# A change to a kernel

A Trainium2 kernel in raw Bass. Each change is traced through the code before it is run; then its result is given, and at the end why.

## The inputs

From the reference program:

~~~python
kernel_name = 'mk_dlrm_tower_d1_rec_r8_695d39'
~~~

The reference program's inputs, by name, type and shape:

~~~text
r_dense_features: float32 [2048, 128]
ids: int32 [2048, 26]
tbl_0: float32 [1000, 128]
tbl_1: float32 [1250, 128]
tbl_2: float32 [1250, 128]
tbl_3: float32 [1000, 128]
tbl_4: float32 [12500, 128]
tbl_5: float32 [125000, 128]
tbl_6: float32 [1250, 128]
tbl_7: float32 [12500, 128]
tbl_8: float32 [1250, 128]
tbl_9: float32 [1000, 128]
tbl_10: float32 [1250, 128]
tbl_11: float32 [12500, 128]
tbl_12: float32 [1000, 128]
tbl_13: float32 [12500, 128]
tbl_14: float32 [12500, 128]
tbl_15: float32 [12500, 128]
tbl_16: float32 [1000, 128]
tbl_17: float32 [12500, 128]
tbl_18: float32 [12500, 128]
tbl_19: float32 [1000, 128]
tbl_20: float32 [1250, 128]
tbl_21: float32 [1000, 128]
tbl_22: float32 [1000, 128]
tbl_23: float32 [1000, 128]
tbl_24: float32 [1250, 128]
tbl_25: float32 [1000, 128]
W_top1: float32 [607, 512]
b_top1: float32 [512]
W_top2: float32 [512, 256]
b_top2: float32 [256]
W_top3: float32 [256, 1]
~~~

## The kernel

This version passes the check below.

~~~python
from contextlib import ExitStack
import concourse.bass as bass
from concourse import mybir
BATCH, FIELDS, DIM = 2048, 26, 128
HOT = [0, 3, 9, 12, 16, 19, 21]
COLD = [f for f in range(FIELDS) if f not in HOT]
HOT_SIZE = 1000
HOT_CHUNKS = 8
HOT_ROWS = HOT_SIZE // HOT_CHUNKS
HOT_BUFFERS = 3
ROWS = FIELDS + 1
PLACES = [0] + [f + 1 for f in COLD] + [f + 1 for f in HOT]
COLD_SLOTS = 1 + len(COLD)
PADDED = 32
PAIRS = ROWS * (ROWS - 1) // 2
PAIR_CHUNKS = 3
CHUNK = PAIRS // PAIR_CHUNKS
SUPER = 256
SUPERS = BATCH // SUPER
HALVES = SUPER // 128
QUADS = 4
STATIONARY = (QUADS - 1) * PADDED + ROWS
GROUPS = SUPER // QUADS
GRAM_CHUNK = 8
GRAM_CHUNKS = GROUPS // GRAM_CHUNK
HALF_CHUNKS = GRAM_CHUNKS // HALVES
HIDDEN1, HIDDEN2 = 512, 256
N1, N2 = HIDDEN1 // 128, HIDDEN2 // 128
COLS_PER_BANK = 8
TURNS = (ROWS - 1 + COLS_PER_BANK - 1) // COLS_PER_BANK
HOT_BANKS = [list(range(k, min(k + 2, len(HOT)))) for k in range(0, len(HOT), 2)]
COLD_BANKS = [list(range(k, min(k + 4, COLD_SLOTS))) for k in range(0, COLD_SLOTS, 4)]
N_HOT, N_COLD = len(HOT_BANKS), len(COLD_BANKS)
COLD_TURNS = HALVES * N_COLD
DVE_COLD = COLD_TURNS // 2
ACT_STORES = N_HOT + COLD_TURNS - DVE_COLD
X_BANKS = 2
ALL_BANKS = X_BANKS + 4
def gathers_of(bank):
    return len([slot for slot in COLD_BANKS[bank] if slot > 0])
def columns_of(turn):
    return [c for c in range(turn * COLS_PER_BANK, (turn + 1) * COLS_PER_BANK) if c < ROWS - 1]
def pair_start(col):
    return col * (ROWS - 1) - col * (col - 1) // 2
def pair_order():
    order = []
    for p in range(ROWS):
        for q in range(p + 1, ROWS):
            low, high = sorted((PLACES[p], PLACES[q]))
            order.append(pair_start(low) + high - low - 1)
    return order
def build(nc, dense, ids, hot_ids, tables, w_dense, w_pairs, w_2, b1, b2, w_3, out):
    f32, f32r, i32 = mybir.dt.float32, mybir.dt.float32r, mybir.dt.int32
    ALU, ACT = mybir.AluOpType, mybir.ActivationFunctionType
    ctx = ExitStack()
    def sb(name, shape, dt=f32):
        return ctx.enter_context(nc.sbuf_tensor(name, shape, dt))
    def sem(name):
        return ctx.enter_context(nc.semaphore(name))
    with ctx:
        ident = sb("ident", [128, 128])
        row_number = sb("row_number", [128, HOT_CHUNKS])
        row_number_int = sb("row_number_int", [128, HOT_CHUNKS], i32)
        index = sb("index", [128, HALVES, len(COLD)], i32)
        cold_rows = sb("cold_rows", [128, HALVES, COLD_SLOTS, DIM])
        hot_index = sb("hot_index", [128, len(HOT), SUPER], i32)
        hot_hi = sb("hot_hi", [HOT_ROWS, len(HOT), HOT_CHUNKS, DIM], f32r)
        hot_lo = sb("hot_lo", [HOT_ROWS, len(HOT), HOT_CHUNKS, DIM], f32r)
        onehot = sb("onehot", [HOT_ROWS, HOT_BUFFERS, HOT_CHUNKS, SUPER], f32r)
        x = sb("x", [DIM, GROUPS, QUADS, PADDED])
        gram = sb("gram", [128, ROWS, GROUPS])
        pairs = sb("pairs", [GROUPS, QUADS, PAIRS])
        dense_hi, dense_lo = sb("dense_hi", [DIM, SUPER], f32r), sb("dense_lo", [DIM, SUPER], f32r)
        pairs_hi = sb("pairs_hi", [CHUNK, PAIR_CHUNKS, SUPER], f32r)
        pairs_lo = sb("pairs_lo", [CHUNK, PAIR_CHUNKS, SUPER], f32r)
        hidden = sb("hidden", [128, (N1 + N2) * SUPER])
        h1_hi, h1_lo = sb("h1_hi", [128, N1, SUPER], f32r), sb("h1_lo", [128, N1, SUPER], f32r)
        h2 = sb("h2", [128, N2, SUPER])
        wd_hi, wd_lo = sb("wd_hi", [DIM, HIDDEN1], f32r), sb("wd_lo", [DIM, HIDDEN1], f32r)
        wp_hi = sb("wp_hi", [CHUNK, PAIR_CHUNKS, HIDDEN1], f32r)
        wp_lo = sb("wp_lo", [CHUNK, PAIR_CHUNKS, HIDDEN1], f32r)
        w2_hi, w2_lo = sb("w2_hi", [128, N1, HIDDEN2], f32r), sb("w2_lo", [128, N1, HIDDEN2], f32r)
        w3_sb = sb("w3_sb", [128, N2])
        bias_1 = sb("bias_1", [128, N1])
        bias_2 = sb("bias_2", [128, N2])
        y = sb("y", [128, BATCH // 128])
        table_size = HOT_CHUNKS * DIM
        staged = x[0:HOT_ROWS].rearrange("p j s r -> p (j s r)").rearrange("p (t n) -> p t n", n=table_size)
        wd_staged = hidden[:, 0:2 * HIDDEN1].rearrange("p (t n) -> p t n", t=2)
        wp_staged = hidden[0:CHUNK, 0:PAIR_CHUNKS * HIDDEN1].rearrange("p (c n) -> p c n", c=PAIR_CHUNKS)
        w2_staged = hidden[:, 0:N1 * HIDDEN2].rearrange("p (c n) -> p c n", c=N1)
        h1 = hidden[:, 0:N1 * SUPER].rearrange("p (n b) -> p n b", n=N1)
        ps_x = ctx.enter_context(nc.psum_tensor("ps_x", [128, ALL_BANKS, 512], f32))
        ps_gram = ps_x[:, X_BANKS:ALL_BANKS, :].rearrange("p k (q n) -> p (k q) n", n=128)
        ps_m = ctx.enter_context(nc.psum_tensor("ps_m", [128, 2, 512], f32))
        ids_loaded = [sem(f"ids_loaded_{h}") for h in range(HALVES)]
        dense_loaded = [sem(f"dense_loaded_{h}") for h in range(HALVES)]
        hot_ids_loaded = sem("hot_ids_loaded")
        table_loaded = [sem(f"table_loaded_{t}") for t in range(len(HOT))]
        hi_ready, lo_ready = sem("hi_ready"), sem("lo_ready")
        gathered = [[sem(f"gathered_{h}_{b}") for b in range(N_COLD)] for h in range(HALVES)]
        small_weights_loaded = sem("small_weights_loaded")
        weights_staged = [sem(f"weights_staged_{k}") for k in range(3)]
        wd_summed = sem("wd_summed")
        weights_hi, weights_lo = sem("weights_hi"), sem("weights_lo")
        padding_cleared = sem("padding_cleared")
        cleared = sem("cleared")
        ident_ready = sem("ident_ready")
        numbered = sem("numbered")
        row_number_ready = sem("row_number_ready")
        onehot_ready = sem("onehot_ready")
        hot_read = sem("hot_read")
        cold_turned = sem("cold_turned")
        stored_act, stored_dve = sem("stored_act"), sem("stored_dve")
        dense_split = [sem("dense_split_act"), sem("dense_split_dve")]
        gram_ready = sem("gram_ready")
        gram_stored = sem("gram_stored")
        cols_turned = sem("cols_turned")
        cols_stored = sem("cols_stored")
        pairs_turned = sem("pairs_turned")
        pairs_split = [sem("pairs_split_act"), sem("pairs_split_dve")]
        l1_ready, l2_ready, l3_ready = sem("l1_ready"), sem("l2_ready"), sem("l3_ready")
        h1_stored = sem("h1_stored")
        h1_split = [sem("h1_split_act"), sem("h1_split_dve")]
        h2_stored = sem("h2_stored")
        y_stored = sem("y_stored")
        y_sent = sem("y_sent")
        def cold_stored(m):
            return m // 2 + 1, (m + 1) // 2
        block = ctx.enter_context(nc.Block())
        @block.sync
        def _(sp):
            def load_ids(h, i):
                sp.dma_start(index[:, h, :], ids[:, h, bass.ds(i, 1), :].rearrange("p o f -> p (o f)")
                             ).then_inc(ids_loaded[h], 16)
            def load_dense(h, i):
                sp.dma_start(cold_rows[:, h, 0, :], dense[:, h, bass.ds(i, 1), :].rearrange("p o d -> p (o d)")
                             ).then_inc(dense_loaded[h], 16)
            def load_hot_ids(i):
                src = hot_ids[bass.ds(i, 1), :].rearrange("o n -> (o n)").partition_broadcast(128)
                sp.dma_start(hot_index[:, :, :].rearrange("p t b -> p (t b)"), src).then_inc(hot_ids_loaded, 16)
            load_ids(0, 0)
            for t in range(len(HOT)):
                sp.dma_start(staged[:, t, :], tables[HOT[t]].rearrange("(p c) d -> p (c d)", c=HOT_CHUNKS)
                             ).then_inc(table_loaded[t], 16)
                if t == 0:
                    load_hot_ids(0)
            load_ids(1, 0)
            load_dense(0, 0)
            load_dense(1, 0)
            for dst, src in ((w3_sb[:, :], w_3), (bias_1[:, :], b1), (bias_2[:, :], b2)):
                sp.dma_start(dst, src).then_inc(small_weights_loaded, 16)
            for k, (dst, src) in enumerate(((wd_staged, w_dense), (wp_staged, w_pairs), (w2_staged, w_2))):
                if k:
                    sp.wait_ge(weights_lo, k)
                sp.dma_start(dst, src).then_inc(weights_staged[k], 16)
            with sp.Fori(0, SUPERS - 1) as i:
                sp.wait_ge(onehot_ready, (i + 1) * len(HOT))
                sp.nop(nofuse=True)
                load_hot_ids(i + 1)
                for h in range(HALVES):
                    sp.wait_ge(cold_turned, i * COLD_TURNS + h * N_COLD + 1)
                    sp.nop(nofuse=True)
                    load_dense(h, i + 1)
                    for b in range(N_COLD):
                        sp.wait_ge(gathered[h][b], (i + 1) * gathers_of(b) * 16)
                    sp.nop(nofuse=True)
                    load_ids(h, i + 1)
            sp.wait_ge(y_stored, SUPERS + 1)
            sp.dma_start(out, y[:, :]).then_inc(y_sent, 16)
            sp.wait_ge(y_sent, 16)
        @block.gpsimd
        def _(pool):
            pool.memset(ident[:, :], 0.0).then_inc(cleared, 1)
            pool.iota(row_number_int[:, :], pattern=[[1, HOT_CHUNKS]], base=0,
                      channel_multiplier=HOT_CHUNKS).then_inc(numbered, 1)
            pool.wait_ge(cleared, 1)
            pool.affine_select(out=ident[:, :], in_=ident[:, :], compare_op=ALU.not_equal, fill=1.0,
                               base=0, pattern=[[-1, 128]], channel_multiplier=1).then_inc(ident_ready, 1)
            def gather(i, first):
                for h in range(HALVES):
                    pool.wait_ge(ids_loaded[h], (i + 1) * 16)
                    pool.nop(nofuse=True)
                    for b in range(N_COLD):
                        if not first:
                            pool.wait_ge(cold_turned, i * COLD_TURNS + (h * N_COLD + b + 1 - COLD_TURNS))
                            pool.nop(nofuse=True)
                        for slot in COLD_BANKS[b]:
                            if slot > 0:
                                pool.indirect_dma_start(
                                    cold_rows[:, h, slot, :], None, tables[COLD[slot - 1]],
                                    bass.IndirectOffsetOnAxis(ap=index[:, h, slot - 1:slot], axis=0),
                                ).then_inc(gathered[h][b], 16)
            gather(0, True)
            with pool.Fori(1, SUPERS) as i:
                gather(i, False)
        def cold_store(m):
            h, b = divmod(m, N_COLD)
            slots = COLD_BANKS[b]
            src = ps_x[:, b % ALL_BANKS, 0:len(slots) * 128].rearrange("d (r b) -> d r b", b=128)
            js = slice(h * GROUPS // HALVES, (h + 1) * GROUPS // HALVES)
            return x[:, js, :, slots[0]:slots[-1] + 1].rearrange("d j s r -> d r (j s)"), src
        def hot_store(a):
            n, first = len(HOT_BANKS[a]), COLD_SLOTS + HOT_BANKS[a][0]
            src = ps_x[:, a % X_BANKS, 0:n * SUPER].rearrange("d (r b) -> d r b", b=SUPER)
            return x[:, :, :, first:first + n].rearrange("d j s r -> d r (j s)"), src
        def gram_copy(c, s):
            at = (c % 2) * GRAM_CHUNK
            src = ps_gram[PADDED * s:PADDED * s + ROWS, at:at + GRAM_CHUNK, s * ROWS:(s + 1) * ROWS]
            dst = gram[PADDED * s:PADDED * s + ROWS, :, c * GRAM_CHUNK:(c + 1) * GRAM_CHUNK]
            return dst.rearrange("g f j -> g j f"), src
        dense_x = x[:, :, :, 0:1].rearrange("d j s r -> d (j s r)")
        def turned_pairs(part, dst):
            chunks = [0, 1] if part == 0 else [2]
            src = ps_m[0:CHUNK, part, 0:len(chunks) * SUPER].rearrange("p (c s j) -> p c s j", c=len(chunks), s=QUADS)
            return dst[:, chunks[0]:chunks[-1] + 1, :].rearrange("p c (j s) -> p c s j", s=QUADS), src
        weights = ((wd_staged[:, 0, :], wd_hi, wd_lo), (wp_staged, wp_hi, wp_lo), (w2_staged, w2_hi, w2_lo))
        @block.scalar
        def _(act):
            def store_hot(i, a):
                act.wait_ge(hot_read, i * len(HOT) + min(2 * a + 2, len(HOT)))
                act.activation(*hot_store(a), ACT.Copy).then_inc(stored_act, 1)
            def supertile(i, last):
                def hot(a):
                    if not last:
                        store_hot(i + 1, a)
                for h in range(HALVES):
                    for m in range(h * N_COLD, (h + 1) * N_COLD):
                        if m % 2 == 0:
                            act.wait_ge(cold_turned, i * COLD_TURNS + m + 1)
                            act.activation(*cold_store(m), ACT.Copy).then_inc(stored_act, 1)
                    for c in range(h * HALF_CHUNKS, (h + 1) * HALF_CHUNKS):
                        act.wait_ge(gram_ready, i * GRAM_CHUNKS + c + 1)
                        for s in range(QUADS):
                            done = act.activation(*gram_copy(c, s), ACT.Copy)
                        done.then_inc(gram_stored, 1)
                act.wait_ge(stored_act, (i + 1) * ACT_STORES)
                act.activation(dense_hi[:, :], dense_x, ACT.Copy).then_inc(dense_split[0], 1)
                hot(0)
                for part in range(2):
                    act.wait_ge(pairs_turned, i * 2 + part + 1)
                    act.activation(*turned_pairs(part, pairs_hi), ACT.Copy).then_inc(pairs_split[0], 1)
                hot(1)
                for n in range(N1):
                    if n % 2 == 0:
                        act.wait_ge(l1_ready, i * 2 + n // 2 + 1)
                    act.activation(h1_hi[:, n, :], ps_m[:, n // 2, (n % 2) * SUPER:(n % 2 + 1) * SUPER],
                                   ACT.Relu, bias=bias_1[:, n:n + 1]).then_inc(h1_split[0], 1)
                hot(2)
                for m in range(N2):
                    act.wait_ge(l2_ready, i * 2 + m + 1)
                    done = act.activation(h2[:, m, :], ps_m[:, m, 0:SUPER], ACT.Relu, bias=bias_2[:, m:m + 1])
                done.then_inc(h2_stored, 1)
                act.wait_ge(l3_ready, i + 1)
                act.activation(y[:, bass.ds(i * HALVES, HALVES)], ps_m[:, 0, 0:HALVES],
                               ACT.Copy).then_inc(y_stored, 1)
                hot(3)
            act.memzero(y[:, :]).then_inc(y_stored, 1)
            for t in range(len(HOT)):
                act.wait_ge(table_loaded[t], 16)
                act.activation(hot_hi[:, t].rearrange("p c d -> p (c d)"), staged[:, t, :],
                               ACT.Copy).then_inc(hi_ready, 1)
            act.wait_ge(lo_ready, len(HOT))
            for a in range(N_HOT):
                store_hot(0, a)
            for k, (staged_w, hi, _) in enumerate(weights):
                if k == 0:
                    act.wait_ge(wd_summed, 1)
                else:
                    act.wait_ge(weights_staged[k], 16)
                act.activation(hi[:], staged_w, ACT.Copy).then_inc(weights_hi, 1)
            act.wait_ge(small_weights_loaded, 3 * 16)
            with act.Fori(0, SUPERS - 1) as i:
                supertile(i, False)
            supertile(SUPERS - 1, True)
        @block.vector
        def _(dve):
            def split_low(t):
                dve.wait_ge(hi_ready, t + 1)
                dve.tensor_tensor(hot_lo[:, t].rearrange("p c d -> p (c d)"), staged[:, t, :],
                                  hot_hi[:, t].rearrange("p c d -> p (c d)").bitcast(f32),
                                  ALU.subtract).then_inc(lo_ready, 1)
            def make_onehot(i, t, first):
                if t >= HOT_BUFFERS:
                    dve.wait_ge(hot_read, i * len(HOT) + t - HOT_BUFFERS + 1)
                elif not first:
                    last_user = max(u for u in range(len(HOT)) if u % HOT_BUFFERS == t)
                    dve.wait_ge(hot_read, (i - 1) * len(HOT) + last_user + 1)
                for c in range(HOT_CHUNKS):
                    done = dve.tensor_scalar(onehot[:, t % HOT_BUFFERS, c, :], hot_index[0:HOT_ROWS, t, :],
                                             row_number[0:HOT_ROWS, c:c + 1], None, ALU.is_equal)
                done.then_inc(onehot_ready, 1)
            def supertile(i, last):
                def onehots(*ts):
                    if not last:
                        for t in ts:
                            make_onehot(i + 1, t, False)
                for h in range(HALVES):
                    for m in range(h * N_COLD, (h + 1) * N_COLD):
                        if m % 2:
                            dve.wait_ge(cold_turned, i * COLD_TURNS + m + 1)
                            dve.tensor_copy(*cold_store(m)).then_inc(stored_dve, 1)
                    if h == 0:
                        if not last:
                            dve.wait_ge(hot_ids_loaded, (i + 2) * 16)
                        onehots(*range(HOT_BUFFERS))
                for t in range(TURNS):
                    dve.wait_ge(cols_turned, i * TURNS + t + 1)
                    for k, f in enumerate(columns_of(t)):
                        n = ROWS - 1 - f
                        at = (k % 2) * GROUPS
                        src = ps_m[at:at + GROUPS, t % 2, (k // 2) * 128:(k // 2 + 1) * 128]
                        src = src.rearrange("j (s g) -> j s g", s=QUADS)
                        done = dve.tensor_copy(pairs[:, :, pair_start(f):pair_start(f) + n], src[:, :, f + 1:ROWS])
                    done.then_inc(cols_stored, 1)
                dve.wait_ge(dense_split[0], i + 1)
                dve.tensor_tensor(dense_lo[:, :], dense_x, dense_hi[:, :].bitcast(f32),
                                  ALU.subtract).then_inc(dense_split[1], 1)
                onehots(3)
                for part in range(2):
                    dve.wait_ge(pairs_split[0], i * 2 + part + 1)
                    chunks = slice(0, 2) if part == 0 else slice(2, 3)
                    for c in range(PAIR_CHUNKS)[chunks]:
                        at = (c % 2) * SUPER
                        src = ps_m[0:CHUNK, part, at:at + SUPER].rearrange("p (s j) -> p s j", s=QUADS)
                        hi, lo = (v[:, c, :].rearrange("p (j s) -> p s j", s=QUADS) for v in (pairs_hi, pairs_lo))
                        done = dve.tensor_tensor(lo, src, hi.bitcast(f32), ALU.subtract)
                    done.then_inc(pairs_split[1], 1)
                onehots(4)
                for n in range(N1):
                    if n % 2 == 0:
                        dve.wait_ge(h1_split[0], i * N1 + n + 2)
                    done = dve.tensor_scalar(h1[:, n, :], ps_m[:, n // 2, (n % 2) * SUPER:(n % 2 + 1) * SUPER],
                                             bias_1[:, n:n + 1], 0.0, ALU.add, ALU.max)
                    if n % 2:
                        done.then_inc(h1_stored, 1)
                for n in range(0, N1, 2):
                    dve.wait_ge(h1_stored, i * 2 + n // 2 + 1)
                    dve.tensor_tensor(h1_lo[:, n:n + 2, :], h1[:, n:n + 2, :], h1_hi[:, n:n + 2, :].bitcast(f32),
                                      ALU.subtract).then_inc(h1_split[1], 1)
                onehots(*range(5, len(HOT)))
            dve.memset(gram[:, :, :], 0.0).then_inc(padding_cleared, 1)
            dve.wait_ge(numbered, 1)
            dve.tensor_copy(row_number[:, :], row_number_int[:, :]).then_inc(row_number_ready, 1)
            dve.wait_ge(row_number_ready, 1)
            for t in range(len(HOT)):
                split_low(t)
                if t == 0:
                    dve.wait_ge(hot_ids_loaded, 16)
                if t < HOT_BUFFERS:
                    make_onehot(0, t, True)
            dve.wait_ge(lo_ready, len(HOT))
            dve.memset(x[:, :, :, ROWS:PADDED], 0.0).then_inc(padding_cleared, 1)
            for t in range(HOT_BUFFERS, len(HOT)):
                make_onehot(0, t, True)
            dve.wait_ge(weights_staged[0], 16)
            dve.tensor_tensor(wd_staged[:, 0, :], wd_staged[:, 0, :], wd_staged[:, 1, :],
                              ALU.add).then_inc(wd_summed, 1)
            for k, (staged_w, hi, lo) in enumerate(weights):
                dve.wait_ge(weights_hi, k + 1)
                dve.tensor_tensor(lo[:], staged_w, hi[:].bitcast(f32), ALU.subtract).then_inc(weights_lo, 1)
            dve.wait_ge(weights_lo, len(weights))
            dve.wait_ge(small_weights_loaded, 3 * 16)
            with dve.Fori(0, SUPERS - 1) as i:
                supertile(i, False)
            supertile(SUPERS - 1, True)
        @block.tensor
        def _(pe):
            def read_hot(i, t, first):
                if t % 2 == 0 and t // 2 >= X_BANKS:
                    pe.wait_ge(stored_act, i * ACT_STORES + t // 2 - X_BANKS + 1)
                if first:
                    pe.wait_ge(lo_ready, t + 1)
                pe.wait_ge(onehot_ready, i * len(HOT) + t + 1)
                o = ps_x[:, (t // 2) % X_BANKS, (t % 2) * SUPER:(t % 2 + 1) * SUPER]
                for c in range(HOT_CHUNKS):
                    for part in (hot_hi, hot_lo):
                        done = pe.matmul(o, part[:, t, c, :], onehot[:, t % HOT_BUFFERS, c, :],
                                         start=c == 0 and part is hot_hi,
                                         stop=c == HOT_CHUNKS - 1 and part is hot_lo)
                done.then_inc(hot_read, 1)
            def split_products(o, terms):
                products = [(w, z) for w_hi, w_lo, z, _ in terms for w, z in ((w_hi, z), (w_lo, z))]
                products += [(w_hi, z_lo) for w_hi, _, _, z_lo in terms]
                for k, (w, z) in enumerate(products):
                    done = pe.matmul(o, w, z, start=k == 0, stop=k == len(products) - 1)
                return done
            def supertile(i, last):
                def hot(*ts):
                    if not last:
                        for t in ts:
                            read_hot(i + 1, t, False)
                for h in range(HALVES):
                    for b in range(N_COLD):
                        if h == 0 and b < X_BANKS:
                            hot_last = max(a for a in range(N_HOT) if a % X_BANKS == b)
                            pe.wait_ge(stored_act, i * ACT_STORES + hot_last + 1)
                        if h > 0 and b == X_BANKS:
                            pe.wait_ge(gram_stored, i * GRAM_CHUNKS + h * HALF_CHUNKS)
                        if b == 0:
                            pe.wait_ge(dense_loaded[h], (i + 1) * 16)
                        pe.wait_ge(gathered[h][b], (i + 1) * gathers_of(b) * 16)
                        for k, slot in enumerate(COLD_BANKS[b]):
                            done = pe.transpose(ps_x[:, b, k * 128:(k + 1) * 128], cold_rows[:, h, slot, :],
                                                ident[:, :])
                        done.then_inc(cold_turned, 1)
                    act_count, dve_count = cold_stored((h + 1) * N_COLD - 1)
                    pe.wait_ge(stored_act, i * ACT_STORES + N_HOT + act_count)
                    pe.wait_ge(stored_dve, i * DVE_COLD + dve_count)
                    for c in range(h * HALF_CHUNKS, (h + 1) * HALF_CHUNKS):
                        if c % HALF_CHUNKS >= 2:
                            pe.wait_ge(gram_stored, i * GRAM_CHUNKS + c - 1)
                        for q in range(GRAM_CHUNK):
                            j = c * GRAM_CHUNK + q
                            done = pe.matmul(ps_gram[0:STATIONARY, (c % 2) * GRAM_CHUNK + q, 0:QUADS * ROWS],
                                             x[:, j, :, :].rearrange("d s r -> d (s r)")[:, 0:STATIONARY],
                                             x[:, j, :, 0:ROWS], start=True, stop=True)
                        done.then_inc(gram_ready, 1)
                hot(0)
                pe.wait_ge(gram_stored, (i + 1) * GRAM_CHUNKS)
                pe.wait_ge(y_stored, i + 1)
                for t in range(TURNS):
                    if t >= 2:
                        pe.wait_ge(cols_stored, i * TURNS + t - 1)
                    else:
                        pe.nop(nofuse=True)
                    for k, f in enumerate(columns_of(t)[::2]):
                        done = pe.transpose(ps_m[:, t % 2, k * 128:(k + 1) * 128],
                                            gram[:, f:f + 2, :].rearrange("q f j -> q (f j)"), ident[:, :])
                    done.then_inc(cols_turned, 1)
                    if t == 1:
                        hot(1)
                hot(2)
                pe.wait_ge(cols_stored, (i + 1) * TURNS)
                pe.nop(nofuse=True)
                for c in range(PAIR_CHUNKS):
                    for s in range(QUADS):
                        at = (c % 2) * SUPER + s * GROUPS
                        done = pe.transpose(ps_m[0:CHUNK, c // 2, at:at + GROUPS],
                                            pairs[:, s, c * CHUNK:(c + 1) * CHUNK], ident[0:GROUPS, 0:GROUPS])
                    if c >= 1:
                        done.then_inc(pairs_turned, 1)
                hot(3)
                pe.wait_ge(dense_split[1], i + 1)
                pe.wait_ge(pairs_split[1], (i + 1) * 2)
                for n in range(N1):
                    w = slice(n * 128, (n + 1) * 128)
                    terms = [(wd_hi[:, w], wd_lo[:, w], dense_hi[:, :], dense_lo[:, :])]
                    terms += [(wp_hi[:, c, w], wp_lo[:, c, w], pairs_hi[:, c, :], pairs_lo[:, c, :])
                              for c in range(PAIR_CHUNKS)]
                    done = split_products(ps_m[:, n // 2, (n % 2) * SUPER:(n % 2 + 1) * SUPER], terms)
                    if n % 2:
                        done.then_inc(l1_ready, 1)
                hot(4)
                pe.wait_ge(h1_split[1], (i + 1) * 2)
                for m in range(N2):
                    w = slice(m * 128, (m + 1) * 128)
                    done = split_products(ps_m[:, m, 0:SUPER], [
                        (w2_hi[:, n, w], w2_lo[:, n, w], h1_hi[:, n, :], h1_lo[:, n, :]) for n in range(N1)])
                    done.then_inc(l2_ready, 1)
                hot(5)
                pe.wait_ge(h2_stored, i + 1)
                for half in range(HALVES):
                    for m in range(N2):
                        done = pe.matmul(ps_m[:, 0, half:half + 1], h2[:, m, half * 128:(half + 1) * 128],
                                         w3_sb[:, m:m + 1], start=m == 0, stop=m == N2 - 1)
                done.then_inc(l3_ready, 1)
                hot(*range(6, len(HOT)))
            for t in range(len(HOT)):
                read_hot(0, t, True)
            pe.wait_ge(ident_ready, 1)
            pe.wait_ge(padding_cleared, 2)
            pe.wait_ge(weights_lo, len(weights))
            with pe.Fori(0, SUPERS - 1) as i:
                supertile(i, False)
            supertile(SUPERS - 1, True)
def kernel(**inputs):
    import numpy as np
    import concourse.bacc as bacc
    from concourse.bass_utils import run_bass_kernel_spmd
    nc = bacc.Bacc("TRN2", target_bir_lowering=False, num_devices=1)
    arrays = {}
    def given(name, array):
        a = np.ascontiguousarray(array)
        arrays[name] = a
        return nc.dram_tensor(name, a.shape, mybir.dt.from_np(a.dtype), kind="ExternalInput").ap()
    def on_partitions(array, p):
        a = np.asarray(array)
        return a.reshape(-1, p, a.shape[-1]).transpose(1, 0, 2)
    all_ids = np.asarray(inputs["ids"])
    dense = given("dense_dram", np.asarray(inputs["r_dense_features"])
                  .reshape(SUPERS, HALVES, 128, DIM).transpose(2, 1, 0, 3))
    ids = given("ids_dram", all_ids[:, COLD].reshape(SUPERS, HALVES, 128, len(COLD)).transpose(2, 1, 0, 3))
    hot_ids = given("hot_ids_dram", all_ids[:, HOT].reshape(SUPERS, SUPER, len(HOT))
                    .transpose(0, 2, 1).reshape(SUPERS, -1))
    tables = [given(f"tbl_{f}_dram", inputs[f"tbl_{f}"]) for f in range(FIELDS)]
    w1 = np.asarray(inputs["W_top1"])
    w_dense = given("w_dense_dram", on_partitions(np.concatenate([w1[:DIM], w1[DIM + PAIRS:]]), DIM))
    w_pairs = given("w_pairs_dram", on_partitions(w1[DIM:DIM + PAIRS][pair_order()], CHUNK))
    w_2 = given("w_2_dram", on_partitions(inputs["W_top2"], 128))
    w_3 = given("w_3_dram", np.asarray(inputs["W_top3"]).reshape(N2, 128).T)
    b1 = given("b1_dram", np.asarray(inputs["b_top1"]).reshape(N1, 128).T)
    b2 = given("b2_dram", np.asarray(inputs["b_top2"]).reshape(N2, 128).T)
    out = nc.dram_tensor("y_dram", (128, BATCH // 128), mybir.dt.float32, kind="ExternalOutput").ap()
    build(nc, dense, ids, hot_ids, tables, w_dense, w_pairs, w_2, b1, b2, w_3, out)
    result = run_bass_kernel_spmd(nc, [arrays], core_ids=[0])
    return result.results[0]["y_dram"].T.reshape(BATCH, 1)
~~~

## The check

Each version is built for the chip and then run in the instruction-level simulator with its race detector on. The run must end, and the outputs must be finite and agree with the reference within bounds. A version can fail by a data race, a semaphore race, a deadlock, NaN or inf, wrong values, a read of memory that it has not written, or a refusal by the build. The simulator fills memory that was never written with NaN and refuses most reads of bytes that still belong to an earlier tile. The race detector takes semaphore waits and drains, with what follows from them, as order. Queue order serves between TensorE's matmuls and transposes, except in the row-tile case below; on another engine it does not order a compute instruction's write after an earlier compute instruction's read, whatever the distance. It also counts as data races, when nothing orders them, two engines on one PSUM bank and 32-partition quadrant, reads included; two matmuls from different row tiles of one tiling mode into one bank and quadrant; and two Pool instructions in which different Q7 cores both read or both write the same 16 partitions, the cores being counted from each operand's start partition. A wait on an engine's compute instruction covers its earlier compute instructions. Most reads of SBUF or PSUM bytes last written under another tensor's name are refused, padding included.

## Change 1, to the kernel above

~~~diff
--- before.py
+++ after.py
@@ -7,7 +7,7 @@
 HOT_SIZE = 1000
 HOT_CHUNKS = 8
 HOT_ROWS = HOT_SIZE // HOT_CHUNKS
-HOT_BUFFERS = 3
+HOT_BUFFERS = 4
 ROWS = FIELDS + 1
 PLACES = [0] + [f + 1 for f in COLD] + [f + 1 for f in HOT]
 COLD_SLOTS = 1 + len(COLD)
@@ -69,13 +69,11 @@
         onehot = sb("onehot", [HOT_ROWS, HOT_BUFFERS, HOT_CHUNKS, SUPER], f32r)
         x = sb("x", [DIM, GROUPS, QUADS, PADDED])
         gram = sb("gram", [128, ROWS, GROUPS])
-        pairs = sb("pairs", [GROUPS, QUADS, PAIRS])
         dense_hi, dense_lo = sb("dense_hi", [DIM, SUPER], f32r), sb("dense_lo", [DIM, SUPER], f32r)
         pairs_hi = sb("pairs_hi", [CHUNK, PAIR_CHUNKS, SUPER], f32r)
         pairs_lo = sb("pairs_lo", [CHUNK, PAIR_CHUNKS, SUPER], f32r)
         hidden = sb("hidden", [128, (N1 + N2) * SUPER])
         h1_hi, h1_lo = sb("h1_hi", [128, N1, SUPER], f32r), sb("h1_lo", [128, N1, SUPER], f32r)
-        h2 = sb("h2", [128, N2, SUPER])
         wd_hi, wd_lo = sb("wd_hi", [DIM, HIDDEN1], f32r), sb("wd_lo", [DIM, HIDDEN1], f32r)
         wp_hi = sb("wp_hi", [CHUNK, PAIR_CHUNKS, HIDDEN1], f32r)
         wp_lo = sb("wp_lo", [CHUNK, PAIR_CHUNKS, HIDDEN1], f32r)
@@ -89,7 +87,9 @@
         wd_staged = hidden[:, 0:2 * HIDDEN1].rearrange("p (t n) -> p t n", t=2)
         wp_staged = hidden[0:CHUNK, 0:PAIR_CHUNKS * HIDDEN1].rearrange("p (c n) -> p c n", c=PAIR_CHUNKS)
         w2_staged = hidden[:, 0:N1 * HIDDEN2].rearrange("p (c n) -> p c n", c=N1)
+        pairs = hidden[0:GROUPS, 0:QUADS * PAIRS].rearrange("j (s k) -> j s k", s=QUADS)
         h1 = hidden[:, 0:N1 * SUPER].rearrange("p (n b) -> p n b", n=N1)
+        h2 = hidden[:, N1 * SUPER:(N1 + N2) * SUPER].rearrange("p (n b) -> p n b", n=N2)
         ps_x = ctx.enter_context(nc.psum_tensor("ps_x", [128, ALL_BANKS, 512], f32))
         ps_gram = ps_x[:, X_BANKS:ALL_BANKS, :].rearrange("p k (q n) -> p (k q) n", n=128)
         ps_m = ctx.enter_context(nc.psum_tensor("ps_m", [128, 2, 512], f32))
@@ -155,17 +155,18 @@
                     sp.wait_ge(weights_lo, k)
                 sp.dma_start(dst, src).then_inc(weights_staged[k], 16)
             with sp.Fori(0, SUPERS - 1) as i:
-                sp.wait_ge(onehot_ready, (i + 1) * len(HOT))
-                sp.nop(nofuse=True)
-                load_hot_ids(i + 1)
                 for h in range(HALVES):
-                    sp.wait_ge(cold_turned, i * COLD_TURNS + h * N_COLD + 1)
-                    sp.nop(nofuse=True)
-                    load_dense(h, i + 1)
                     for b in range(N_COLD):
                         sp.wait_ge(gathered[h][b], (i + 1) * gathers_of(b) * 16)
                     sp.nop(nofuse=True)
                     load_ids(h, i + 1)
+                    if h == 0:
+                        sp.wait_ge(onehot_ready, (i + 1) * len(HOT))
+                        sp.nop(nofuse=True)
+                        load_hot_ids(i + 1)
+                    sp.wait_ge(cold_turned, i * COLD_TURNS + h * N_COLD + 1)
+                    sp.nop(nofuse=True)
+                    load_dense(h, i + 1)
             sp.wait_ge(y_stored, SUPERS + 1)
             sp.dma_start(out, y[:, :]).then_inc(y_sent, 16)
             sp.wait_ge(y_sent, 16)
@@ -229,13 +230,16 @@
                         if m % 2 == 0:
                             act.wait_ge(cold_turned, i * COLD_TURNS + m + 1)
                             act.activation(*cold_store(m), ACT.Copy).then_inc(stored_act, 1)
+                    if h == HALVES - 1:
+                        own, others = cold_stored(h * N_COLD)
+                        act.wait_ge(stored_act, i * ACT_STORES + N_HOT + own)
+                        act.wait_ge(stored_dve, i * DVE_COLD + others)
+                        act.activation(dense_hi[:, :], dense_x, ACT.Copy).then_inc(dense_split[0], 1)
                     for c in range(h * HALF_CHUNKS, (h + 1) * HALF_CHUNKS):
                         act.wait_ge(gram_ready, i * GRAM_CHUNKS + c + 1)
                         for s in range(QUADS):
                             done = act.activation(*gram_copy(c, s), ACT.Copy)
                         done.then_inc(gram_stored, 1)
-                act.wait_ge(stored_act, (i + 1) * ACT_STORES)
-                act.activation(dense_hi[:, :], dense_x, ACT.Copy).then_inc(dense_split[0], 1)
                 hot(0)
                 for part in range(2):
                     act.wait_ge(pairs_turned, i * 2 + part + 1)
@@ -246,11 +250,11 @@
                         act.wait_ge(l1_ready, i * 2 + n // 2 + 1)
                     act.activation(h1_hi[:, n, :], ps_m[:, n // 2, (n % 2) * SUPER:(n % 2 + 1) * SUPER],
                                    ACT.Relu, bias=bias_1[:, n:n + 1]).then_inc(h1_split[0], 1)
-                hot(2)
                 for m in range(N2):
                     act.wait_ge(l2_ready, i * 2 + m + 1)
                     done = act.activation(h2[:, m, :], ps_m[:, m, 0:SUPER], ACT.Relu, bias=bias_2[:, m:m + 1])
                 done.then_inc(h2_stored, 1)
+                hot(2)
                 act.wait_ge(l3_ready, i + 1)
                 act.activation(y[:, bass.ds(i * HALVES, HALVES)], ps_m[:, 0, 0:HALVES],
                                ACT.Copy).then_inc(y_stored, 1)
@@ -304,6 +308,9 @@
                         if not last:
                             dve.wait_ge(hot_ids_loaded, (i + 2) * 16)
                         onehots(*range(HOT_BUFFERS))
+                dve.wait_ge(dense_split[0], i + 1)
+                dve.tensor_tensor(dense_lo[:, :], dense_x, dense_hi[:, :].bitcast(f32),
+                                  ALU.subtract).then_inc(dense_split[1], 1)
                 for t in range(TURNS):
                     dve.wait_ge(cols_turned, i * TURNS + t + 1)
                     for k, f in enumerate(columns_of(t)):
@@ -313,10 +320,6 @@
                         src = src.rearrange("j (s g) -> j s g", s=QUADS)
                         done = dve.tensor_copy(pairs[:, :, pair_start(f):pair_start(f) + n], src[:, :, f + 1:ROWS])
                     done.then_inc(cols_stored, 1)
-                dve.wait_ge(dense_split[0], i + 1)
-                dve.tensor_tensor(dense_lo[:, :], dense_x, dense_hi[:, :].bitcast(f32),
-                                  ALU.subtract).then_inc(dense_split[1], 1)
-                onehots(3)
                 for part in range(2):
                     dve.wait_ge(pairs_split[0], i * 2 + part + 1)
                     chunks = slice(0, 2) if part == 0 else slice(2, 3)
@@ -334,10 +337,10 @@
                                              bias_1[:, n:n + 1], 0.0, ALU.add, ALU.max)
                     if n % 2:
                         done.then_inc(h1_stored, 1)
-                for n in range(0, N1, 2):
-                    dve.wait_ge(h1_stored, i * 2 + n // 2 + 1)
-                    dve.tensor_tensor(h1_lo[:, n:n + 2, :], h1[:, n:n + 2, :], h1_hi[:, n:n + 2, :].bitcast(f32),
-                                      ALU.subtract).then_inc(h1_split[1], 1)
+                        dve.wait_ge(h1_stored, i * 2 + n // 2 + 1)
+                        dve.tensor_tensor(h1_lo[:, n - 1:n + 1, :], h1[:, n - 1:n + 1, :],
+                                          h1_hi[:, n - 1:n + 1, :].bitcast(f32),
+                                          ALU.subtract).then_inc(h1_split[1], 1)
                 onehots(*range(5, len(HOT)))
             dve.memset(gram[:, :, :], 0.0).then_inc(padding_cleared, 1)
             dve.wait_ge(numbered, 1)
@@ -379,10 +382,12 @@
                                          start=c == 0 and part is hot_hi,
                                          stop=c == HOT_CHUNKS - 1 and part is hot_lo)
                 done.then_inc(hot_read, 1)
-            def split_products(o, terms):
+            def split_products(o, terms, lo_split, lo_count):
                 products = [(w, z) for w_hi, w_lo, z, _ in terms for w, z in ((w_hi, z), (w_lo, z))]
                 products += [(w_hi, z_lo) for w_hi, _, _, z_lo in terms]
                 for k, (w, z) in enumerate(products):
+                    if k == 2 * len(terms) and lo_split is not None:
+                        pe.wait_ge(lo_split, lo_count)
                     done = pe.matmul(o, w, z, start=k == 0, stop=k == len(products) - 1)
                 return done
             def supertile(i, last):
@@ -442,21 +447,26 @@
                         done.then_inc(pairs_turned, 1)
                 hot(3)
                 pe.wait_ge(dense_split[1], i + 1)
+                pe.wait_ge(pairs_split[0], (i + 1) * 2)
                 pe.wait_ge(pairs_split[1], (i + 1) * 2)
                 for n in range(N1):
                     w = slice(n * 128, (n + 1) * 128)
                     terms = [(wd_hi[:, w], wd_lo[:, w], dense_hi[:, :], dense_lo[:, :])]
                     terms += [(wp_hi[:, c, w], wp_lo[:, c, w], pairs_hi[:, c, :], pairs_lo[:, c, :])
                               for c in range(PAIR_CHUNKS)]
-                    done = split_products(ps_m[:, n // 2, (n % 2) * SUPER:(n % 2 + 1) * SUPER], terms)
+                    done = split_products(ps_m[:, n // 2, (n % 2) * SUPER:(n % 2 + 1) * SUPER], terms, None, None)
                     if n % 2:
                         done.then_inc(l1_ready, 1)
                 hot(4)
-                pe.wait_ge(h1_split[1], (i + 1) * 2)
+                pe.wait_ge(h1_split[0], (i + 1) * N1)
+                pe.wait_ge(h1_stored, i * 2 + 1)
                 for m in range(N2):
+                    if m == 1:
+                        pe.wait_ge(h1_stored, (i + 1) * 2)
                     w = slice(m * 128, (m + 1) * 128)
                     done = split_products(ps_m[:, m, 0:SUPER], [
-                        (w2_hi[:, n, w], w2_lo[:, n, w], h1_hi[:, n, :], h1_lo[:, n, :]) for n in range(N1)])
+                        (w2_hi[:, n, w], w2_lo[:, n, w], h1_hi[:, n, :], h1_lo[:, n, :]) for n in range(N1)],
+                        h1_split[1] if m == 0 else None, (i + 1) * 2)
                     done.then_inc(l2_ready, 1)
                 hot(5)
                 pe.wait_ge(h2_stored, i + 1)
~~~

### Trace

1. The diff, hunk by hunk.
 - `HOT_BUFFERS` 3→4: `onehot` slots and their waits.
 - `pairs` and `h2` become views of `hidden`, sharing its columns with `h1`.
 - SP loop: `load_ids` moves first, `load_hot_ids` and `load_dense` later.
 - ACT: `dense_hi` moves ahead of the half-1 gram copies with new counts; `hot(2)` moves after the h2 stores.
 - DVE: `dense_lo` moves ahead of the turns; `onehots(3)` is dropped; `h1_lo` moves into the h1 loop.
 - PE: `split_products` gains an inner wait; layer 1 gains `pairs_split[0]`; layer 2 waits on `h1_split[0]` and `h1_stored`, and on `h1_split[1]` only at its lo products.

2. Constants: 7 hot, 20 cold slots, N_COLD=5, N_HOT=4, COLD_TURNS=10, DVE_COLD=5, ACT_STORES=9, GRAM_CHUNKS=8, TURNS=4, PAIRS=351, N1=4, N2=2.

3. Space. `onehot` grows by 8192 B per partition; `pairs` (5616) and `h2` (2048) go: net +528. Sum: ident, numbers and index 728; cold_rows 20480; hot_index 7168; hot_hi/lo 57344; onehot 32768; x 32768; gram 6912; dense 2048; pairs_hi/lo 6144; hidden 6144; h1_hi/lo 8192; wd 4096; wp 12288; w2 8192; small ones 96. That is 205368 of about 212,800, so about 7,400 B remain. The views fit: `pairs` takes 1404 of 1536 columns, `h2` takes 1024:1536.

4. Onehot slots. Are all seven still made, in order? `onehots(*range(HOT_BUFFERS))` makes 0–3, then `onehots(4)`, then 5 and 6. Supertile i makes i+1: t=0..3 have last users 4, 5, 6, 3, so the waits are `hot_read` i*7+5, +6, +7, +4, all met by reads done in PE's supertile i-1 (or its prologue). t=4 waits (i+1)*7+1, from PE `hot(0)` after the gram, which needs only onehot 0. t=5, 6 wait +2, +3, from `hot(1)` and `hot(2)`. PE `hot(4)` needs onehot 4, made before DVE's h1 work; `hot(5)` needs onehot 5, whose DVE predecessors need only layer 1. Prologue: t=4 waits `hot_read` 1, which PE reaches from slot 0. No cycle appears.

5. SP order. In trip i SP waits `gathered[0]` at (i+1) counts, loads ids, waits `onehot_ready` (i+1)*7, loads hot ids, then waits `cold_turned` i*10+1 for dense. Could DVE's `hot_ids_loaded` (i+2)*16 starve? Pool's gathers of i need ids loaded in trip i-1 and `cold_turned` of i-1; the onehots of i were finished in supertile i-1. Neither needs the current DVE step. For i=0 the prologue supplies both; for i=6 the last load is for supertile 7. Each overwrite still has its reader's wait in front: `gathered` for `index`, `onehot_ready` for `hot_index`, `cold_turned` for `cold_rows`. The same waits put each increment after the previous value's consumer, so no wait can be met by the wrong one.

6. `dense_hi` early. Slot 0 is written by m=0 (ACT) and m=5 (DVE). `cold_stored(5)` gives 3, 3. ACT waits `stored_act` i*9+7, its own m=4 and hence m=0, and `stored_dve` i*5+3, which is m=5 after 1 and 3. So both halves are written. Stores m=6, 7, 8, 9 may still run, but write slots 4–19, disjoint bytes. Is the old `dense_hi` free? ACT has waited for `cold_turned` of m=6 in this supertile, and PE issued that after the earlier layer 1 and after waiting `dense_split[1]`. It is free. DVE reaches m=5 after onehots 0–3, which closed in step 4, so there is no deadlock.

7. `dense_lo` early. DVE waits `dense_split[0]` i+1, which carries ACT's waits on both stores. The old `dense_lo` was read by layer 1 of i-1, before the `cold_turned` that DVE has passed. The next write of slot 0, m=0 or m=5 of i+1, waits `cold_turned`, which follows PE's `dense_split[1]` wait, covering both ACT's and DVE's reads.

8. `pairs` in `hidden`. Who touches these bytes before DVE's first turn copy of supertile i? For i=0, staged weights: DVE itself waits `weights_lo` 3, and ACT's reads are behind `weights_hi`. For i≥1: h1 reads by DVE end in `h1_split[1]`, which PE waits for at m=0; h2 writes end in `h2_stored`, awaited by PE; h2 reads are PE's own layer 3. All precede the `cols_turned` that DVE waits on.
 After the pairs are written: PE waits `cols_stored` (i+1)*4 and transposes them. DVE's h1 write over columns 0:1024 waits `h1_split[0]`, which follows ACT's `l1_ready`, which follows the transposes in PE order. ACT's h2 write over 1024:1404 waits `l2_ready`, later still. PE's `cols_stored` wait orders the DVE pair writes before ACT's overwrite too.
 All names refer to the one tensor `hidden`, so the last-writer-name rule is met. All 351 pair columns are rewritten each supertile before the transposes; h2 is fully written before layer 3.

9. DVE h1 loop. n=0 waits `h1_split[0]` i*4+2; n=1 increments `h1_stored` to i*2+1, and the following `wait_ge(h1_stored, i * 2 + n // 2 + 1)` is i*2+1. The slice is 0:2, whose `h1_hi` halves are stored. n=2 waits i*4+4, n=3 brings i*2+2, slice 2:4. ACT writing `h1_hi` 2 and 3 during the first subtract touches other bytes. The same-engine read-after-write has its semaphore.

10. Layer 2 banks. `ps_m` bank 0 holds n=0, 1. PE's m=0 start follows `h1_split[0]` (i+1)*4, all ACT reads, and `h1_stored` i*2+1, DVE's reads of n=0, 1. DVE may still read bank 1, a different bank. m=1 waits `h1_stored` (i+1)*2, so bank 1 is free. Could a lo operand be read early? Eight hi-operand products come first; k=8 equals `2 * len(terms)` and waits `h1_split[1]` (i+1)*2. m=1 has no wait of its own, but follows m=0 in PE order. Sums are unchanged, and one group is open in bank 0.

11. Layer 1 waits both split semaphores for pairs, plus `dense_split[1]`, which implies `dense_split[0]`. `lo_split` None skips the inner wait there.

12. ACT `hot(2)` after h2: it waits `hot_read` (i+1)*7+6, and PE's `hot(5)` stands before its `h2_stored` wait. ACT's h2 needs only `l2_ready`. The `stored_act` order stays hot 0–3 then cold, so PE's counts for banks 0 and 1 (+3, +4) hold. PE `hot(6)` needs +2, from ACT `hot(1)`.

13. Weighing: no fault was found. The riskiest new access is h1/h2 overwriting `pairs` in `hidden`; it is closed by ACT's `l1_ready` and `l2_ready` waits and, for the next supertile, by PE's `h1_split[1]` and `h2_stored` waits. Next is m=0's early write of bank 0, closed by `pe.wait_ge(h1_stored, i * 2 + 1)`. The forecast is a pass.

Verdict before the run: it passes the check (chance of passing: 92 in 100).

### Result

The version passed the check.

## Why change 1 passed

A near version failed with a data race:

~~~text
RaceCondition: Single-core race (core 0)
READ(x) without proper synchronization with prior op WRITE(x) which is DVE instruction #105, but this READ is only synchronized with DVE instructions through #72.
Prior Instruction I-837 : DVE TensorCopy wait:S[cold_turned]>=R[DVE_tmp_834] out=[dt.float32@x_set+4096:[[8192, 128], [1, 4], [32, 128]]] in=[dt.float32@ps_x_set:[[3072, 128], [1, 512]]]  update:S[stored_dve]++1
Current Instruction I-533 : ACT Activation wait:S[stored_act]>=R[Activation_tmp_530] out=[dt.float32r@dense_hi_set:[[256, 128], [1, 256]]] in=[dt.float32@x_set:[[8192, 128], [32, 256]], 0, 1, 0] func=ActivationFunctionType.Copy  update:S[dense_split_act]++1
~~~

From that version to this one:

~~~diff
--- before.py
+++ after.py
@@ -232,5 +232,7 @@
                             act.activation(*cold_store(m), ACT.Copy).then_inc(stored_act, 1)
                     if h == HALVES - 1:
-                        act.wait_ge(stored_act, (i + 1) * ACT_STORES)
+                        own, others = cold_stored(h * N_COLD)
+                        act.wait_ge(stored_act, i * ACT_STORES + N_HOT + own)
+                        act.wait_ge(stored_dve, i * DVE_COLD + others)
                         act.activation(dense_hi[:, :], dense_x, ACT.Copy).then_inc(dense_split[0], 1)
                     for c in range(h * HALF_CHUNKS, (h + 1) * HALF_CHUNKS):
~~~

`dense_x` covers slot 0 of both halves of `x`. For half 1 that slot comes from cold bank 0, m=5, which `if m % 2:` gives to DVE. In the kernel before the change, ACT read `dense_x` only after all `gram_ready` waits. PE raises those after its own `stored_dve` wait, so the DVE store was ordered indirectly. The change moves the read ahead of the half-1 gram copies and loses that path.

The new pair of waits replaces it. `cold_stored(5)` gives 3 and 3: `stored_act` i\*9+7 covers ACT's m=0, 2, 4, and `stored_dve` i\*5+3 covers DVE's m=1, 3, 5. Stores m=6 to 9 write slots 4 to 19, which the read does not touch.

The near version waited only for `stored_act`, an ACT counter. Its message names the pair: I-837, a DVE TensorCopy to `x_set+4096` with four slots by 128 columns, incrementing `stored_dve`, against I-533, the ACT read of `x_set` into `dense_hi_set`. Offset 4096 elements is half 1 (32\*4\*32), and the four slots are 0 to 3, so this is m=5. The deciding rule, that engines are ordered only through semaphores, is on the Trainium skill's architecture page. The message shows the checker applying it.

On a chip. No chip run of this version is shown, and a pass in the simulator leaves that open.

The trace in hindsight. The forecast was right. Step 6 decided it: it assigned half 1 of slot 0 to DVE's m=5 and counted `stored_dve` i\*5+3 as the wait that covers it. Step 13 ranked the `hidden` overlay as the riskier access; the near run shows the `dense_hi` read failing once its DVE wait is missing. The simulator's pass settles the doubts about the `hidden` views, the four `onehot` slots and the early bank 0 matmul for the checker only.

To carry over. When a read moves ahead of waits that ordered it only through another engine, list every engine that writes the bytes it reads and check that a wait on each one's counter, at the right count, or a chain of waits or drains that covers its write, still stands before it.
